# Embedding lookups, token mean and a three-layer MLP with sigmoid output

A Trainium2 kernel in Tile, and a series of changes to it. Each change is traced through the code, then its result is given.

The kernel walks batch tiles of 128 rows in 11 steps each. Small-table lookups become one-hot matrices on DVE, count matrices by matmuls on PE, and then matmuls of the counts with a three-term bf16 split of the tables, summed in `pg_tile` and reduced into a feature buffer `g`. Token rows are gathered by POOL into a ring and added up on DVE in PSUM, and finished features are transposed into `x_ring`, from which blocks of one to four tiles pass through the MLP on PE and ACT. `Program.record` compares the byte ranges of every SBUF or PSUM access with earlier ones and turns an overlap that needs ordering and is not yet ordered into a semaphore wait, and `emit` then issues everything in recorded order. Different columns of one PSUM bank do not overlap for `record`, so bank sharing between PE and DVE has to follow from other waits.

## The inputs

The reference program's inputs, by name, type and shape:

~~~text
r_token_idx: int32 [16384, 32]
r_mh1_idx: int32 [16384, 20]
r_mh2_idx: int32 [16384, 20]
r_mh3_idx: int32 [16384, 20]
r_oh1_idx: int32 [16384]
r_oh2_idx: int32 [16384]
r_oh3_idx: int32 [16384]
r_oh4_idx: int32 [16384]
L0_rec_word_emb: float32 [50000, 300]
L0_rec_emb_mh1: float32 [1000, 64]
L0_rec_emb_mh2: float32 [5000, 64]
L0_rec_emb_mh3: float32 [10000, 64]
L0_rec_emb_oh1: float32 [100, 64]
L0_rec_emb_oh2: float32 [50, 64]
L0_rec_emb_oh3: float32 [20, 64]
L0_rec_emb_oh4: float32 [1000, 64]
L0_rec_wide_mh1: float32 [1000, 1]
L0_rec_wide_mh2: float32 [5000, 1]
L0_rec_wide_mh3: float32 [10000, 1]
L0_rec_wide_oh1: float32 [100, 1]
L0_rec_wide_oh2: float32 [50, 1]
L0_rec_wide_oh3: float32 [20, 1]
L0_rec_wide_oh4: float32 [1000, 1]
L0_rec_W1: float32 [748, 1024]
L0_rec_b1: float32 [1024]
L0_rec_W2: float32 [1024, 512]
L0_rec_b2: float32 [512]
L0_rec_W3: float32 [512, 256]
L0_rec_b3: float32 [256]
L0_rec_Wd: float32 [256, 1]
L0_rec_bd: float32 [1]
~~~

## The kernel

This version passes the check below.

~~~python
from bisect import bisect
from contextlib import ExitStack
import concourse.bass as bass
import concourse.tile as tile
from concourse import mybir
from concourse.masks import make_identity
from concourse._compat import with_exitstack
F32 = mybir.dt.float32
BF16 = mybir.dt.bfloat16
FP8 = mybir.dt.float8e3
I32 = mybir.dt.int32
U32 = mybir.dt.uint32
U16 = mybir.dt.uint16
U8 = mybir.dt.uint8
SIZES = {F32: 4, I32: 4, U32: 4, BF16: 2, U16: 2, FP8: 1, U8: 1}
AF = mybir.ActivationFunctionType
ALU = mybir.AluOpType
AX = mybir.AxisListType
P = 128
N_TOK, TOK_D = 32, 300
N_MH, EMB = 20, 64
ROW = EMB + 1
D1, D2, D3 = 1024, 512, 256
TOK_GROUP = 2
TOK_LAG = 3
TOK_BUFS = 6
HOT_BUFS = 2
LEAD = 0.7
LANES = 8
WAKE = 27
EARLY = 3
BLOCK = 256
LAYER_TILES = 4
TWOS, ONES = 8, 4
SLOTS = 2 * LAYER_TILES
FRONT_STEPS = 24
FRONT_PACE = 2.0
TILE_STEPS = 10.4
TILE_STEPS_SUMS = 8.5
TILE_STEPS_LAST = 9.0
STORE_LAG = 2
H2_CHUNKS = (0, 1, 2, 4)
HALF = P // 2
UPPER = 256.0
COUNT = 64.0
N_SMALL = 3 * N_MH + 4
ONEHOT = 6
SPLIT = 7
PART = 3 * SPLIT
STEPS = -(-HALF // ONEHOT)
TABLE_PACE = 1.5
LAYER_TIME = 2.5
SMALL = ("e1", "o4", "e2", "e3", "o1", "o2", "o3")
WIDE_IN_FRONT = ("mh1", "mh3", "oh2", "oh4")
COLUMN = {f: k * ROW for k, f in enumerate(("e1", "e2", "e3", "o1", "o2", "o3", "o4"))}
TOK_AT = 7 * ROW
WIDE_AT = COLUMN["o4"]
G_COLS = TOK_AT + TOK_D
IDX_MH = N_TOK
IDX_COLS = N_TOK + N_SMALL
class Instruction:
    __slots__ = ("emit", "sequencer", "stream", "tick", "waits", "known", "signals", "value", "batch")
    def __init__(self, emit, sequencer, stream):
        self.emit, self.sequencer, self.stream = emit, sequencer, stream
        self.signals = False
        self.batch = [self]
    def knows(self, stream):
        return self.tick if stream == self.stream else self.known.get(stream, 0)
class Queue:
    def __init__(self, program, name, engine):
        self.program, self.name, self.engine = program, name, engine
    def __getattr__(self, method):
        def record(*args, **operands):
            aps = [x for x in args if isinstance(x, bass.AP)]
            named = {k: x for k, x in operands.items() if isinstance(x, bass.AP)}
            outs = [named.pop("out")] if "out" in named else [aps.pop(0)]
            call = getattr(self.engine, method)
            return self.program.record(
                lambda: call(*args, **operands), self.name, self.name, aps + list(named.values()), outs
            )
        return record
class Program:
    def __init__(self, tc):
        self.tc, self.nc = tc, tc.nc
        self.engines = {
            "PE": self.nc.tensor,
            "DVE": self.nc.vector,
            "ACT": self.nc.scalar,
            "POOL": self.nc.gpsimd,
            "SP": self.nc.sync,
        }
        self.tensor, self.vector, self.scalar, self.gpsimd = (
            Queue(self, name, self.engines[name]) for name in ("PE", "DVE", "ACT", "POOL")
        )
        self.streams, self.in_order, self.ticks, self.members = {}, [], [], []
        for name in ("PE", "DVE", "ACT", "POOL"):
            self.stream(name, True)
        self.known = {name: {} for name in self.engines}
        self.accesses, self.program = {}, []
        self.lanes = 0
        self.taken = {}
        self.work, self.borders = [0], []
    def stream(self, name, in_order=False):
        if name not in self.streams:
            self.streams[name] = len(self.in_order)
            self.in_order.append(in_order)
            self.ticks.append(0)
            self.members.append([])
        return self.streams[name]
    @staticmethod
    def region(ap):
        size = SIZES[ap.dtype]
        pitch = size_of(ap.tensor)
        at = int(ap.offset) * size
        p0, b0 = divmod(at, pitch)
        dims = [(int(step), int(n)) for step, n in ap.ap]
        span = sum((n - 1) * abs(step) for step, n in dims[1:])
        stripe = (0, 0, 0)
        free = [(step, n) for step, n in dims[1:] if n > 1]
        if len(free) > 1 and all(step > 0 for step, _ in free):
            outer = max(free)
            width = 1 + sum((n - 1) * step for step, n in free if (step, n) != outer)
            at = b0 % (outer[0] * size)
            if at + width * size <= outer[0] * size:
                stripe = (outer[0] * size, at, at + width * size)
        return p0, p0 + dims[0][1], b0, b0 + (span + 1) * size, stripe
    @staticmethod
    def apart(one, other):
        return one[0] == other[0] > 0 and (one[2] <= other[1] or other[2] <= one[1])
    @staticmethod
    def covers(one, other):
        return not one[0] or one[0] == other[0] and one[1] <= other[1] and other[2] <= one[2]
    def record(self, emit, sequencer, stream, reads, writes, clear=(), batch=None):
        ins = Instruction(emit, sequencer, self.stream(stream))
        if batch is not None:
            batch.append(ins)
            ins.batch = batch
        needed = {}
        def need(other):
            other = other.batch[-1]
            if other.batch is ins.batch:
                return
            if other.stream == ins.stream and stream == "PE":
                return
            best = needed.get(other.stream)
            if best is None or best.tick < other.tick:
                needed[other.stream] = other
        regions = [(self.region(ap), ap.tensor.name, False) for ap in reads if on_chip(ap)]
        regions += [(self.region(ap), ap.tensor.name, True) for ap in writes if on_chip(ap)]
        for (p0, p1, b0, b1, one), name, write in regions:
            for (q0, q1, c0, c1, two, wrote, _), other in self.accesses.get(name, {}).items():
                if (write or wrote) and p0 < q1 and q0 < p1 and b0 < c1 and c0 < b1:
                    if not self.apart(one, two):
                        need(other)
            if name in self.taken and not write and sequencer != "PE":
                banks, bank = self.taken.pop(name)
                banks.free.append(bank)
        for other in clear:
            need(other)
        known = self.known[sequencer]
        waits = [o for s, o in needed.items() if known.get(s, 0) < o.tick]
        waits = [
            o
            for o in waits
            if not any(d is not o and d.knows(o.stream) >= o.tick for d in waits)
        ]
        if waits:
            known = dict(known)
            for o in waits:
                for s, tick in o.known.items():
                    if known.get(s, 0) < tick:
                        known[s] = tick
                known[o.stream] = max(known.get(o.stream, 0), o.tick)
                o.signals = True
            self.known[sequencer] = known
        ins.waits = waits
        self.ticks[ins.stream] += 1
        ins.tick = self.ticks[ins.stream]
        ins.known = known
        self.members[ins.stream].append(ins)
        if stream == "PE":
            columns = columns_of(writes[0])
            passes = 4 if all(ap.dtype == F32 for ap in reads) else 1
            self.work.append(self.work[-1] + columns * passes)
        for region, name, write in regions:
            p0, p1, b0, b1, stripe = region
            held = self.accesses.setdefault(name, {})
            if write:
                for key in [
                    k
                    for k in held
                    if p0 <= k[0] and k[1] <= p1 and b0 <= k[2] and k[3] <= b1
                    and self.covers(stripe, k[4])
                ]:
                    if held[key] is not ins:
                        del held[key]
        for region, name, write in regions:
            self.accesses[name][(*region, write, ins.stream)] = ins
        self.program.append(ins)
        return ins
    def dma(self, queue, lane=None, **operands):
        name = "SP" if queue is self.nc.sync else "ACT"
        clear = ()
        if lane is None:
            lane = f"lane{self.lanes % LANES}"
            self.lanes += 1
            before = self.members[self.stream(lane)]
            clear = before[-1:]
        out, in_ = operands["out"], operands["in_"]
        return self.record(lambda: queue.dma_start(**operands), name, lane, [in_], [out], clear)
    def step_begins(self):
        self.borders.append(self.work[-1])
    def matmul_at(self, step):
        k = int(step)
        if not 1 <= k < len(self.borders):
            return ()
        begin = self.borders[k]
        length = (self.borders[k + 1] if k + 1 < len(self.borders) else 2 * begin - self.borders[k - 1]) - begin
        place = bisect(self.work, begin + (step - k) * length) - 1
        members = self.members[self.stream("PE")]
        return (members[min(max(place, 1), len(members)) - 1],)
    def gather(self, lane, out, table, index, batch, buffer, clear=()):
        def emit():
            return self.nc.gpsimd.indirect_dma_start(
                out=out,
                out_offset=None,
                in_=table,
                in_offset=bass.IndirectOffsetOnAxis(ap=index, axis=0),
            )
        ins = self.record(emit, "POOL", lane, [index], [out if batch else buffer], clear, batch)
        ins.waits.sort(key=lambda o: o not in clear)
        return ins
    def emit(self, last):
        semaphores = {}
        counts = [0] * len(self.in_order)
        def semaphore(s):
            if s not in semaphores:
                name = next(n for n, k in self.streams.items() if k == s)
                semaphores[s] = self.tc.alloc_semaphore(f"sem_{name}")
            return semaphores[s]
        for s, ordered in enumerate(self.in_order):
            if any(not ordered or i.signals for i in self.members[s]):
                semaphore(s)
        def wait(engine, waits):
            for k in range(0, len(waits), 2):
                ins = engine.wait_ge(semaphore(waits[k].stream), waits[k].value)
                for o in waits[k + 1 : k + 2]:
                    ins.wait_op(semaphore(o.stream), o.value, "sem-ge")
        with self.tc.tile_critical():
            for ins in self.program:
                engine, waits = self.engines[ins.sequencer], ins.waits
                wait(engine, waits[1:])
                made = ins.emit()
                for o in waits[:1]:
                    made.wait_op(semaphore(o.stream), o.value, "sem-ge")
                s = ins.stream
                if not self.in_order[s]:
                    counts[s] += 16
                    made.then_inc(semaphore(s), 16)
                elif ins.signals:
                    counts[s] += 1
                    made.then_inc(semaphore(s), 1)
                ins.value = counts[s]
                assert counts[s] < 32768
            wait(self.engines["SP"], last)
def columns_of(ap):
    n = 1
    for _, size in list(ap.ap)[1:]:
        n *= int(size)
    return n
def size_of(tensor):
    n = 1
    for d in list(tensor.shape)[1:]:
        n *= int(d)
    return n * SIZES[tensor.dtype]
def on_chip(ap):
    return ap.space in (bass.MemoryType.SB, bass.MemoryType.PSUM)
class Banks:
    def __init__(self, program, pool, shape, name, bufs):
        self.program = program
        self.free = [
            pool.tile(shape, F32, name=f"{name}{k}", tag=f"{name}{k}") for k in range(bufs)
        ]
    def next(self):
        if not self.free:
            self.flush()
        bank = self.free.pop(0)
        self.program.taken[bank.tensor.name] = (self, bank)
        return bank
class Ring:
    def __init__(self, pool, shape, dtype, name, bufs):
        self.all = [
            pool.tile(shape, dtype, name=f"{name}{k}", tag=f"{name}{k}") for k in range(bufs)
        ]
        self.used = 0
    def next(self):
        self.used += 1
        return self.all[(self.used - 1) % len(self.all)]
    @property
    def slot(self):
        return (self.used - 1) % len(self.all)
@with_exitstack
def kernel_body(
    ctx: ExitStack,
    tc: tile.TileContext,
    idx: bass.AP,
    word: bass.AP,
    mh1: bass.AP,
    mh2: bass.AP,
    mh3: bass.AP,
    oh1: bass.AP,
    oh2: bass.AP,
    oh3: bass.AP,
    oh4: bass.AP,
    w1: bass.AP,
    b1: bass.AP,
    w2: bass.AP,
    b2: bass.AP,
    w3: bass.AP,
    b3: bass.AP,
    wd: bass.AP,
    bd: bass.AP,
    out: bass.AP,
):
    nc = tc.nc
    B = out.shape[0]
    NSUB, N = BLOCK // P, LAYER_TILES * P
    M1, M2, M3 = D1 // P, D2 // P, D3 // P
    NK = 6
    tables = {"e1": mh1, "o4": oh4, "e2": mh2, "e3": mh3, "o1": oh1, "o2": oh2, "o3": oh3}
    slices, n_h = {}, 0
    for f in SMALL:
        n = -(-tables[f].shape[0] // P)
        slices[f] = (n_h, n_h + n)
        n_h += n
    program = Program(tc)
    core, nc = nc, program
    pool = ctx.enter_context(tc.tile_pool(name="sbuf", bufs=1))
    psum = ctx.enter_context(tc.tile_pool(name="psum", bufs=1, space=bass.MemoryType.PSUM))
    def tile_of(shape, dtype, name):
        return pool.tile(shape, dtype, name=name, tag=name)
    tokp = Ring(pool, [P, TOK_GROUP * TOK_D], F32, "tok_rows", TOK_BUFS)
    idxp = Ring(pool, [P, NSUB, N_TOK], I32, "it", 4)
    ix_tile = tile_of([P, 2, N_SMALL], I32, "ix")
    low_tile = tile_of([P, max(2 * N_SMALL, n_h)], I32, "low")
    keys_tile = tile_of([P, max(4 * N_SMALL, n_h)], BF16, "keys")
    scp = Ring(pool, [P, P, 2, 2], BF16, "sc", 2)
    ohp = Ring(pool, [P, 2 * ONEHOT, n_h], BF16, "hot", HOT_BUFS)
    cp = Ring(pool, [P, n_h, HALF], U16, "cnt", 2)
    gp = Ring(pool, [P, G_COLS], F32, "g", 3)
    wp = Ring(pool, [P, 1], F32, "wide", 2)
    x_ring = tile_of([P, SLOTS, NK, P], F32, "x")
    shared = {
        "even": x_ring.rearrange("p s k c -> p (s k c)")[:, (SLOTS - 2) * NK * P :],
        "odd": tile_of([P, max(M1 * N, PART * ROW)], F32, "odd"),
    }
    ps_h = Banks(program, psum, [P, 512], "ph", 2)
    ps_c = Banks(program, psum, [P, 2, 512], "pc", 2)
    pg_tile = psum.tile([P, 512], F32, name="pg", tag="pg")
    own = psum.tile([P, 512], F32, name="own", tag="own")
    chunk_rows = [
        [(0, 300, 428)],
        [(0, 428, 556)],
        [(0, 556, 684)],
        [(1, 684, 748), (1 + EMB, 0, TOK_D - 2 * P)],
        [(0, TOK_D - 2 * P, TOK_D - P)],
        [(0, TOK_D - P, TOK_D)],
    ]
    chunk_k = [max(at + b - a for at, a, b in rows) for rows in chunk_rows]
    chunk_at = [1, 1 + 2 * ROW, 1 + 4 * ROW, WIDE_AT, G_COLS - 2 * P, G_COLS - P]
    N_EARLY = 3
    def sync_dma(**operands):
        return program.dma(core.sync, **operands)
    ident = tile_of([P, P], F32, "ident")
    make_identity(nc, ident)
    ident_bf = tile_of([P, P], BF16, "ident_bf")
    nc.vector.tensor_copy(ident_bf, ident)
    scale = tile_of([P, NK], F32, "scale")
    nc.vector.memset(scale, 1.0)
    nc.vector.memset(scale[:, 0:1], 1.0 / N_MH)
    nc.vector.memset(scale[0:EMB, 1:2], 1.0 / N_MH)
    nc.vector.memset(scale[:, 4:6], 1.0 / N_TOK)
    nc.vector.tensor_reduce(scale[:, 3:4], ident[:, 0 : 1 + EMB], AX.X, ALU.add)
    nc.vector.tensor_scalar(
        scale[:, 3:4], scale[:, 3:4], 1.0 - 1.0 / N_TOK, 1.0 / N_TOK, op0=ALU.mult, op1=ALU.add
    )
    tok_sum = own[:, 128 : 128 + TOK_D]
    iota_i = low_tile[:, 0:n_h]
    nc.gpsimd.iota(iota_i, pattern=[[1, n_h]], base=0, channel_multiplier=0)
    iota_s = keys_tile[:, 0:n_h]
    nc.vector.tensor_copy(iota_s, iota_i)
    nc.vector.tensor_copy(own[:, 0 : n_h // 2], iota_s.bitcast(F32))
    iota = own[:, 0 : n_h // 2].bitcast(BF16)
    first = tile_of([P, 1, N_SMALL], I32, "first")
    lookups = [("e1", N_MH), ("e2", N_MH), ("e3", N_MH), ("o1", 1), ("o2", 1), ("o3", 1), ("o4", 1)]
    at = 0
    for f, n in lookups:
        nc.vector.memset(first[:, :, at : at + n], slices[f][0])
        at += n
    terms = tile_of([P, n_h, 3 * ROW], BF16, "terms")
    early_use = gp.all[-1]
    minus_count = early_use[:, 0 : P // 2].bitcast(BF16)
    nc.vector.tensor_single_scalar(minus_count, ident, -1.0 / COUNT, op=ALU.mult)
    zeros = early_use[:, P // 2 : P // 2 + ROW]
    nc.vector.memset(zeros, 0.0)
    def load_tables(part0, tag):
        raw = shared[tag][:, 0 : PART * ROW].rearrange("p (h d) -> p h d", d=ROW)
        for f in SMALL:
            table, (h0, h1) = tables[f], slices[f]
            full, rest = divmod(table.shape[0], P)
            a, b = max(h0, part0), min(h0 + full, part0 + PART)
            if a < b:
                sync_dma(
                    out=raw[:, a - part0 : b - part0, :],
                    in_=table[(a - h0) * P : (b - h0) * P, :].rearrange("(h p) d -> p h d", p=P),
                )
            if rest and part0 <= h0 + full < part0 + PART:
                sync_dma(out=raw[rest:P, h0 + full - part0, :], in_=zeros[rest:P, :])
                sync_dma(out=raw[0:rest, h0 + full - part0, :], in_=table[full * P :, :])
        return raw
    def convert_tables():
        tags = ("even", "odd")
        parts = range(0, n_h, PART)
        raws = [load_tables(parts[k], tags[k]) for k in range(2)]
        yield
        pieces = []
        for k, part0 in enumerate(parts):
            for at in range(part0, min(part0 + PART, n_h), SPLIT):
                pieces.append((k, at, min(at + SPLIT, part0 + PART, n_h)))
        def term(p, c):
            _, a, b = pieces[p]
            return terms[:, a:b, c * ROW : (c + 1) * ROW]
        def rows(p):
            k, a, b = pieces[p]
            return raws[k][:, a - parts[k] : b - parts[k], :]
        def make(p, c):
            if c == 0:
                nc.scalar.activation(term(p, 0), rows(p), AF.Copy, scale=COUNT)
                return
            _, a, b = pieces[p]
            left = ps_h.next()[:, 0 : (b - a) * ROW].rearrange("p (h d) -> p h d", d=ROW)
            nc.tensor.matmul(left, ident, rows(p), start=True, stop=False)
            for k in range(c):
                nc.tensor.matmul(left, minus_count, term(p, k), start=False, stop=(k == c - 1))
            nc.scalar.activation(term(p, c), left, AF.Copy, scale=COUNT)
        for step in range(len(pieces) + 2):
            for c in (2, 1, 0):
                if 0 <= step - c < len(pieces):
                    make(step - c, c)
            k, _, b = pieces[min(max(step - 2, 0), len(pieces) - 1)]
            if step >= 2 and b in parts and k + 2 < len(parts):
                raws.append(load_tables(parts[k + 2], tags[k % 2]))
            yield 1
    w1_sb = tile_of([P, NK, D1], F32, "w1_sb")
    w2_sb = tile_of([P, M1, D2], F32, "w2_sb")
    w3_sb = tile_of([P, M2, D3], F32, "w3_sb")
    wd_sb = tile_of([P, M3], F32, "wd_sb")
    b1_sb = tile_of([P, M1], F32, "b1_sb")
    b2_sb = tile_of([P, M2], F32, "b2_sb")
    b3_sb = tile_of([P, M3], F32, "b3_sb")
    bd_sb = tile_of([1, 1], F32, "bd_sb")
    def load_weights():
        nc.vector.memset(w1_sb[0:1, 3, :], 0.0)
        for k, rows in enumerate(chunk_rows):
            for at, a, b in rows:
                sync_dma(out=w1_sb[at : at + b - a, k, :], in_=w1[a:b, :])
        sync_dma(out=w2_sb, in_=w2.rearrange("(k p) m -> p k m", p=P))
        sync_dma(out=w3_sb, in_=w3.rearrange("(k p) m -> p k m", p=P))
        for sb, dram in ((wd_sb, wd), (b1_sb, b1), (b2_sb, b2), (b3_sb, b3), (bd_sb, bd)):
            sync_dma(out=sb, in_=dram)
    g_of = {}
    def features(t):
        if t not in g_of:
            g_of[t] = gp.next()
        return g_of[t]
    tiles_all = B // P
    n_groups = N_TOK // TOK_GROUP
    n_all = B // P * n_groups + TOK_LAG
    summed = set()
    token_indices = {}
    def add_up(t, q, rows):
        a, b = rows
        if q == 0:
            nc.vector.tensor_add(tok_sum, a, b)
        else:
            nc.vector.tensor_add(tok_sum, tok_sum, a)
            to = tok_sum
            if q == n_groups - 1:
                to = features(t)[:, TOK_AT:G_COLS]
                summed.add(t)
            nc.vector.tensor_add(to, tok_sum, b)
    def tokens():
        under_way = []
        for n in range(n_all):
            if n < n_all - TOK_LAG:
                t, q = divmod(n, n_groups)
                it = token_indices[t // NSUB][:, t % NSUB, :].bitcast(U32)
                tok_rows, batch = tokp.next(), []
                rows = []
                for r in range(TOK_GROUP):
                    j = q * TOK_GROUP + r
                    rows.append(tok_rows[:, r * TOK_D : (r + 1) * TOK_D])
                    at = (n + (r + 0.5) / TOK_GROUP - front) / pace + FRONT_STEPS
                    clear = program.matmul_at(at - LEAD) if n >= front else ()
                    program.gather(
                        f"gather{tokp.slot}", rows[-1], word, it[:, j : j + 1], batch, tok_rows, clear
                    )
                under_way.append((t, q, rows))
            if n >= TOK_LAG:
                add_up(*under_way.pop(0))
            yield 1
    def load_indices(blk):
        b0 = blk * BLOCK
        it = idxp.next()
        sync_dma(
            out=it, in_=idx[b0 : b0 + BLOCK, 0:N_TOK].rearrange("(s p) c -> p s c", p=P)
        )
        ix = ix_tile
        sync_dma(
            out=ix, in_=idx[b0 : b0 + BLOCK, IDX_MH:IDX_COLS].rearrange("(p f) c -> p f c", f=2)
        )
        token_indices[blk] = it
        return ix
    def lookup_keys(ix):
        low = low_tile[:, 0 : 2 * N_SMALL].rearrange("p (w c) -> p w c", w=2)
        nc.vector.tensor_single_scalar(low, ix, P - 1, op=ALU.bitwise_and)
        nc.vector.tensor_single_scalar(ix, ix, 7, op=ALU.logical_shift_right)
        keys = keys_tile[:, 0 : 4 * N_SMALL].rearrange("p (w c) -> p w c", w=2)
        view = keys.rearrange("p w (f c) -> p w f c", f=2)
        nc.vector.tensor_copy(view[:, 0], low)
        nc.vector.tensor_add(view[:, 1], ix, first.to_broadcast([P, 2, N_SMALL]))
        return keys
    def key_columns(keys):
        two = ps_c.next()
        pk = two[:, 0, 0:P].bitcast(BF16).rearrange("p (w c) -> p w c", w=2)
        for w in range(2):
            nc.tensor.transpose(pk[:, w, :], keys[:, w, :], ident_bf)
        sc = scp.next()
        def evict():
            nc.vector.tensor_copy(
                sc.rearrange("p c w d -> p w c d"), pk.unsqueeze(3).to_broadcast([P, 2, P, 2])
            )
        return sc, evict
    def one_hots(sc, s, i):
        b = i * ONEHOT
        rows = min(ONEHOT, HALF - b)
        hot = ohp.next()
        shape = [P, 2 * rows, n_h // 2, 2]
        at = s * HALF + b
        nc.vector.tensor_tensor(
            hot[:, 0 : 2 * rows, :].rearrange("p i (n d) -> p i n d", d=2),
            iota.rearrange("p (n d) -> p n d", d=2).unsqueeze(1).to_broadcast(shape),
            sc[:, at : at + rows].rearrange("p b w d -> p (b w) d").unsqueeze(2).to_broadcast(shape),
            ALU.is_equal,
        )
        upper = hot.rearrange("p (k w) n -> p k w n", w=2)[HALF:P, 0:rows, 0, 0:P]
        nc.scalar.activation(upper, upper, AF.Copy, scale=UPPER)
        return hot
    def counts(cnt, hot, i):
        b = i * ONEHOT
        rows = min(ONEHOT, HALF - b)
        n = rows // 2
        pc = ps_c.next()
        for k in range(rows):
            at = k % n * n_h
            nc.tensor.matmul(
                pc[:, k // n, at : at + n_h], hot[:, 2 * k, 0:P], hot[:, 2 * k + 1, :], start=True, stop=True
            )
        nc.scalar.activation(
            cnt[:, :, b : b + rows].rearrange("l h (g k) -> l h g k", g=2),
            pc[:, :, 0 : n * n_h].rearrange("l g (k h) -> l h g k", h=n_h),
            AF.Copy,
        )
    def field_columns(g, pair):
        a, b = COLUMN[pair[0]], COLUMN[pair[-1]]
        by_field = g[:, 0:TOK_AT].rearrange("p (f d) -> p f d", d=ROW)
        return by_field[:, a // ROW : b // ROW + 1 : max((b - a) // ROW, 1)]
    def small_sums(t, cnt):
        by_slice = cnt.bitcast(FP8)
        for i in (0, 2, 4, 6):
            pair = SMALL[i : i + 2]
            n = len(pair)
            pg = pg_tile[:, 0 : 2 * 3 * ROW].rearrange("p (f d) -> p f d", f=2)
            def evict(pair=pair, n=n, pg=pg):
                nc.vector.tensor_reduce(
                    field_columns(features(t), pair),
                    pg[:, 0:n, :].rearrange("p f (c d) -> p f d c", c=3),
                    AX.X,
                    ALU.add,
                )
            for j, f in enumerate(pair):
                h0, h1 = slices[f]
                for h in range(h0, h1):
                    nc.tensor.matmul(
                        pg[:, j, :], by_slice[:, h, :], terms[:, h, :], start=(h == h0), stop=(h == h1 - 1)
                    )
                    yield evict if f == pair[-1] and h == h1 - 1 else None
    def wide_term(g):
        wide = wp.next()
        nc.vector.tensor_reduce(
            wide,
            g[:, 2 * ROW - 1 : 8 * ROW - 1].rearrange("p (c d) -> p c d", d=2 * ROW)[:, :, 0:2],
            AX.XY,
            ALU.add,
        )
        nc.vector.tensor_add(g[:, WIDE_AT : WIDE_AT + 1], wide, g[:, 0:1])
    class Block:
        def __init__(self, first, n):
            self.first, self.n, self.missing = first, n * P, NK * n
            at = first % SLOTS
            self.x = x_ring[:, at : at + n]
        def transpose(self, t, ks):
            at = t - self.first
            g = features(t)
            n = 3
            banks = len(ks) // n
            if banks > 1:
                two = ps_c.next()
            else:
                two = ps_h.next()[:, 0 : n * P].unsqueeze(1)
            pt = two[:, :, 0 : n * P].rearrange("p a (c b) -> p a c b", c=n)
            for j, k in enumerate(ks):
                c = chunk_at[k]
                nc.tensor.transpose(pt[:, j // n, j % n, :], g[:, c : c + P], ident)
            self.missing -= len(ks)
            def evict():
                nc.vector.tensor_tensor(
                    self.x[:, at, ks[0] : ks[-1] + 1, :].rearrange("p (a c) b -> p a c b", a=banks),
                    pt,
                    scale[:, ks[0] : ks[-1] + 1]
                    .rearrange("p (a c) -> p a c", a=banks)
                    .unsqueeze(3)
                    .to_broadcast([P, banks, n, P]),
                    ALU.mult,
                )
            return evict
        def chunk(self, k):
            return self.x[: chunk_k[k], :, k, :]
        def wide(self):
            return self.x[0:1, :, 3, :]
    def early_part(block):
        part = []
        for pair in range(2):
            two = ps_c.next()
            part += [two[:, 0, :], two[:, 1, :]]
        part.append(pg_tile)
        for m, to in enumerate(part):
            for k in range(N_EARLY):
                nc.tensor.matmul(
                    to[:, 0 : block.n],
                    w1_sb[: chunk_k[k], k, m * P : (m + 1) * P],
                    block.chunk(k)[:, 0],
                    start=(k == 0),
                    stop=False,
                )
        return part
    pending, rows_out, stores = [], [], []
    def flush_rows():
        while rows_out:
            rows_out.pop(0)()
    def flush_stores(all_of_them=False):
        for entry in list(stores):
            entry[0] -= 1
            if all_of_them or entry[0] < 0:
                stores.remove(entry)
                entry[1]()
    def flush_outputs():
        while pending:
            pending.pop(0)()
    ps_h.flush = flush_outputs
    def N_of(src):
        return src.shape[-1] * (src.shape[1] if len(src.shape) == 3 else 1)
    def layer(dst, weights, bias, srcs, n_out, part=None):
        n = N_of(srcs[0])
        for m in range(n_out):
            if rows_out:
                if m:
                    flush_rows()
                else:
                    flush_outputs()
            begun = part is not None and m < len(part)
            ph = part[m] if begun else ps_h.next()
            for k, src in enumerate(srcs):
                if begun and k < N_EARLY:
                    continue
                if k == len(srcs) - 1:
                    flush_outputs()
                to = ph[:, 0:n]
                if len(src.shape) == 3:
                    to = to.rearrange("p (a b) -> p a b", b=P)
                nc.tensor.matmul(
                    to,
                    weights[: src.shape[0], k, m * P : (m + 1) * P],
                    src,
                    start=(k == 0),
                    stop=(k == len(srcs) - 1),
                )
                if k < len(srcs) - 1:
                    yield 1
            def evict(m=m, ph=ph):
                to, of = dst(m), ph[:, 0:n]
                if len(to.shape) == 3:
                    of = of.rearrange("p (a b) -> p a b", b=P)
                nc.scalar.activation(to, of, AF.Relu, bias=bias[:, m : m + 1])
            pending.append(evict)
            yield 1
    def mlp(block, part=None):
        n = block.n
        odd = shared["odd"].rearrange("p (m n) -> p m n", n=N)
        def h13(m):
            return odd[:, m, 0:n]
        def h2(m):
            return block.x[:, :, H2_CHUNKS[m], :]
        yield from layer(h13, w1_sb, b1_sb, [block.chunk(k) for k in range(NK)], M1, part)
        yield from layer(h2, w2_sb, b2_sb, [h13(k) for k in range(M1)], M2)
        flush_outputs()
        yield from layer(h13, w3_sb, b3_sb, [h2(k) for k in range(M2)], M3)
        def finish():
            po = ps_h.next()
            po = po[0:1, 0:n].rearrange("o (a b) -> o a b", b=P)
            y = block.wide()
            nc.tensor.matmul(po, ident[0:1, 0:1], y, start=True, stop=False)
            for k in range(M3):
                nc.tensor.matmul(
                    po,
                    wd_sb[:, k : k + 1],
                    h13(k).rearrange("p (a b) -> p a b", b=P),
                    start=False,
                    stop=(k == M3 - 1),
                )
            nc.scalar.activation(y, po, AF.Sigmoid, bias=bd_sb)
            b0 = block.first * P
            def store():
                sync_dma(out=out[b0 : b0 + n, :].rearrange("(a b) o -> o a b", b=P), in_=y)
            stores.append([STORE_LAG, store])
        rows_out.append(finish)
    class Paced:
        def __init__(self, gen, size=1):
            self.gen, self.size, self.done = gen, size, 0
        def to(self, size):
            while self.done < size:
                work = next(self.gen, self)
                if work is self:
                    return
                self.done += (work or 0) * self.size
        def finish(self):
            for _ in self.gen:
                pass
    n_of = {f: slices[f][1] - slices[f][0] for f in SMALL}
    sizes_of_pairs = [sum(n_of[f] for f in SMALL[i : i + 2]) for i in (0, 2, 4, 6)]
    large = -(-sizes_of_pairs[1] // 7)
    early_sums = {1: sizes_of_pairs[0], 9: sizes_of_pairs[2], **{i: large for i in range(3, 8)}}
    early_sums[8] = sizes_of_pairs[1] - 6 * large
    late_sums = {2: large, 10: sizes_of_pairs[3]}
    sums_done = [0]
    for i in range(STEPS):
        sums_done.append(min(sums_done[-1] + early_sums.get(i, 0) + late_sums.get(i, 0), n_h))
    later = []
    def run_sums(gen, n, step, due):
        for _ in range(n):
            evict = next(gen, None)
            if evict:
                later.append((due, evict))
    def flush(step):
        for entry in [e for e in later if e[0] <= step]:
            later.remove(entry)
            entry[1]()
    tiles = B // P
    n_steps = tiles * STEPS + WAKE
    mlp_work = NK * M1 + M1 * M2 + M2 * M3
    sizes = [LAYER_TILES] * ((tiles - 2 * TWOS - ONES) // LAYER_TILES) + [2] * TWOS + [1] * ONES
    ends = [n for k, size in enumerate(sizes) for n in [sum(sizes[: k + 1])] * size]
    block_of = {}
    front = FRONT_STEPS * FRONT_PACE
    pace = (n_all - front) / (n_steps - FRONT_STEPS)
    def tokens_by(step):
        return min(FRONT_PACE * step, front + pace * (step - FRONT_STEPS))
    def speed(step):
        left = n_steps - step
        return 1 / (TILE_STEPS if left > WAKE else TILE_STEPS_SUMS if left > STEPS + EARLY else TILE_STEPS_LAST)
    def start(block):
        layers = Paced(mlp(block), LAYER_TIME * block.n / P)
        layers.total = mlp_work * layers.size
        return layers
    def block_for(t):
        if t not in block_of:
            n = ends[t] - t
            block = Block(t, n)
            block_of.update({t + k: block for k in range(n)})
        return block_of[t]
    ix = load_indices(0)
    toks = Paced(tokens())
    tables_on_chip = convert_tables()
    next(tables_on_chip)
    tables_on_chip = Paced(tables_on_chip)
    sc, evict = key_columns(lookup_keys(ix))
    evict()
    hot = one_hots(sc, 0, 0)
    layers, cnt, sums, waiting, complete = None, None, None, [], []
    for step in range(n_steps):
        t, i = divmod(step, STEPS)
        program.step_begins()
        s = t % NSUB
        blk = t // NSUB + 1
        more = blk * NSUB < tiles
        if i == 0:
            sums = small_sums(t - 1, cnt) if 1 <= t <= tiles else None
            if t < tiles:
                if s == 0 and t:
                    sc = next_sc
                cnt = cp.next()
        if t < tiles:
            hot_now = hot
            if more and s == 0 and i == 0:
                ix = load_indices(blk)
            if more and s == 0 and i == 8:
                next_keys = lookup_keys(ix)
            if i < STEPS - 1:
                hot = one_hots(sc, s, i + 1)
            elif t + 1 < tiles:
                hot = one_hots(next_sc if s == NSUB - 1 else sc, (s + 1) % NSUB, 0)
            flush_outputs()
            counts(cnt, hot_now, i)
            tables_on_chip.to(TABLE_PACE * (step - 2))
            if t == 1 and i == STEPS - 1:
                load_weights()
        else:
            flush_outputs()
        if sums:
            run_sums(sums, early_sums.get(i, 0), step, step)
        outputs = list(rows_out)
        if waiting and step >= waiting[0][0]:
            _, k, ks = waiting[0]
            if k in summed or ks[0] < N_EARLY and k == tiles - 1:
                waiting.pop(0)
                block = block_for(k)
                later.append((step, block.transpose(k, ks)))
                if not block.missing:
                    complete.append(block)
                    completed = step
        if complete and layers is None and step > completed:
            layers, target = start(complete.pop(0)), 0
        toks.to(tokens_by(step + 1))
        if t < tiles and more and s == 1 and i == (5 if t > 1 else 9):
            next_sc, evict = key_columns(next_keys)
            later.append((step, evict))
        ahead = 0
        if sums:
            ahead = n_h * (i + 1) / STEPS - sums_done[i + 1]
        if layers:
            target += mlp_work * LAYER_TIME * speed(step)
            layers.to(target + ahead)
            if layers.done >= layers.total:
                layers.finish()
                target -= layers.total
                layers = start(complete.pop(0)) if complete else None
        if sums:
            run_sums(sums, late_sums.get(i, 0), step, step + 1)
        flush(step)
        if outputs and rows_out[: len(outputs)] == outputs:
            flush_rows()
        flush_stores()
        if i == 0 and 2 <= t <= tiles + 1:
            wide_term(features(t - 2))
            if t - 2 < tiles - 1:
                waiting.append((step + 2, t - 2, range(NK)))
            else:
                waiting.append((step + 1, t - 2, range(N_EARLY)))
                waiting.append((step + 2, t - 2, range(N_EARLY, NK)))
        if step == n_steps - EARLY:
            part = early_part(block_of[tiles - 1])
    while complete or layers:
        if layers:
            layers.finish()
        layers = Paced(mlp(complete.pop(0))) if complete else None
    flush_outputs()
    flush_rows()
    for _, k, ks in waiting:
        block = block_for(k)
        block.transpose(k, ks)()
    Paced(mlp(block, part)).finish()
    flush_outputs()
    flush_rows()
    flush_stores(True)
    program.emit([program.members[program.stream(f"lane{k}")][-1] for k in range(LANES)])
def kernel(**inputs):
    import numpy as np
    import concourse.bacc as bacc
    from concourse.bass_utils import run_bass_kernel_spmd
    a = {k: np.asarray(v) for k, v in inputs.items()}
    def w(name):
        return a["L0_rec_" + name]
    batch = a["r_token_idx"].shape[0]
    indices = [a["r_token_idx"], a["r_mh1_idx"], a["r_mh2_idx"], a["r_mh3_idx"]]
    indices += [a[f"r_oh{i}_idx"][:, None] for i in (1, 2, 3, 4)]
    laid = {"idx": np.concatenate(indices, axis=1), "word_emb": w("word_emb")}
    for t in ("mh1", "mh2", "mh3", "oh1", "oh2", "oh3", "oh4"):
        row = [w("emb_" + t), w("wide_" + t)]
        laid[t] = np.concatenate(row[::-1] if t in WIDE_IN_FRONT else row, axis=1)
    for i in (1, 2, 3):
        laid[f"W{i}"] = w(f"W{i}")
        laid[f"b{i}"] = w(f"b{i}").reshape(-1, P).T
    laid["Wd"] = w("Wd").reshape(-1, P).T
    laid["bd"] = w("bd").reshape(1, 1)
    nc = bacc.Bacc("TRN2", target_bir_lowering=False, num_devices=1)
    arrays, args = {}, []
    for name, x in laid.items():
        x = np.ascontiguousarray(x)
        arrays[f"in_{name}_dram"] = x
        args.append(
            nc.dram_tensor(
                f"in_{name}_dram", x.shape, mybir.dt.from_np(x.dtype), kind="ExternalInput"
            ).ap()
        )
    args.append(nc.dram_tensor("out_0_dram", (batch, 1), F32, kind="ExternalOutput").ap())
    with tile.TileContext(nc) as tc:
        kernel_body(tc, *args)
    r = run_bass_kernel_spmd(nc, [arrays], core_ids=[0])
    return r.results[0]["out_0_dram"]
~~~

## The check

Each version is built for the chip and then run in the instruction-level simulator with its race detector on. The run must end, and the outputs must be finite and agree with the reference within bounds. A version can fail by a data race (a PSUM bank conflict among them), a semaphore race, a deadlock, NaN or inf, wrong values, a read of memory that it has not written, or a refusal by the build. The simulator fills memory that was never written with NaN and refuses most reads of bytes that still belong to an earlier tile. Tile gives a tile its slot at its first write; tiles of one tag take their slots in the order in which the code first writes them, while other ready work may be reordered; a deadlock over slots is found when the kernel is built.

## Change 1, to the kernel above

This one passes the check and is taken as given; some later changes start from it.

~~~diff
--- before.py
+++ after.py
@@ -23,8 +23,8 @@
 D1, D2, D3 = 1024, 512, 256
 TOK_GROUP = 2
 TOK_LAG = 3
-TOK_BUFS = 6
-HOT_BUFS = 2
+TOK_BUFS = 5
+HOT_BUFS = 3
 LEAD = 0.7
 LANES = 8
 WAKE = 27
~~~

## Change 2, on top of change 1

~~~diff
--- before.py
+++ after.py
@@ -51,6 +51,7 @@
 TABLE_PACE = 1.5
 LAYER_TIME = 2.5
 SMALL = ("e1", "o4", "e2", "e3", "o1", "o2", "o3")
+GROUPS = (("e1", "o4"), ("e2", "e3"), ("o1", "o2", "o3"))
 WIDE_IN_FRONT = ("mh1", "mh3", "oh2", "oh4")
 COLUMN = {f: k * ROW for k, f in enumerate(("e1", "e2", "e3", "o1", "o2", "o3", "o4"))}
 TOK_AT = 7 * ROW
@@ -577,17 +578,21 @@
         return by_field[:, a // ROW : b // ROW + 1 : max((b - a) // ROW, 1)]
     def small_sums(t, cnt):
         by_slice = cnt.bitcast(FP8)
-        for i in (0, 2, 4, 6):
-            pair = SMALL[i : i + 2]
-            n = len(pair)
+        for fields in GROUPS:
+            pair = fields[:2]
             pg = pg_tile[:, 0 : 2 * 3 * ROW].rearrange("p (f d) -> p f d", f=2)
-            def evict(pair=pair, n=n, pg=pg):
+            last = pg_tile[:, 2 * 3 * ROW : 2 * 3 * ROW + ROW]
+            def evict(fields=fields, pair=pair, pg=pg, last=last):
+                g = features(t)
+                for f in fields[2:]:
+                    nc.vector.tensor_copy(g[:, COLUMN[f] : COLUMN[f] + ROW], last)
                 nc.vector.tensor_reduce(
-                    field_columns(features(t), pair),
-                    pg[:, 0:n, :].rearrange("p f (c d) -> p f d c", c=3),
+                    field_columns(g, pair),
+                    pg.rearrange("p f (c d) -> p f d c", c=3),
                     AX.X,
                     ALU.add,
                 )
+            work = []
             for j, f in enumerate(pair):
                 h0, h1 = slices[f]
                 for h in range(h0, h1):
@@ -747,14 +752,14 @@
             for _ in self.gen:
                 pass
     n_of = {f: slices[f][1] - slices[f][0] for f in SMALL}
-    sizes_of_pairs = [sum(n_of[f] for f in SMALL[i : i + 2]) for i in (0, 2, 4, 6)]
-    large = -(-sizes_of_pairs[1] // 7)
-    early_sums = {1: sizes_of_pairs[0], 9: sizes_of_pairs[2], **{i: large for i in range(3, 8)}}
-    early_sums[8] = sizes_of_pairs[1] - 6 * large
-    late_sums = {2: large, 10: sizes_of_pairs[3]}
+    n_sums = [sum(n_of[f] for f in fields[:2]) + 3 * sum(n_of[f] for f in fields[2:]) for fields in GROUPS]
+    large = -(-n_sums[1] // 7)
+    early_sums = {1: n_sums[0], **{i: large for i in range(3, 8)}, 10: n_sums[2]}
+    early_sums[8] = n_sums[1] - 6 * large
+    late_sums = {2: large}
     sums_done = [0]
     for i in range(STEPS):
-        sums_done.append(min(sums_done[-1] + early_sums.get(i, 0) + late_sums.get(i, 0), n_h))
+        sums_done.append(sums_done[-1] + early_sums.get(i, 0) + late_sums.get(i, 0))
     later = []
     def run_sums(gen, n, step, due):
         for _ in range(n):
@@ -846,7 +851,7 @@
             later.append((step, evict))
         ahead = 0
         if sums:
-            ahead = n_h * (i + 1) / STEPS - sums_done[i + 1]
+            ahead = sums_done[-1] * (i + 1) / STEPS - sums_done[i + 1]
         if layers:
             target += mlp_work * LAYER_TIME * speed(step)
             layers.to(target + ahead)
~~~

The change groups the small fields by `GROUPS`, has `evict` copy `last` into the `o3` columns, and recomputes the step counts from `n_sums`, while the matmul loop still walks `pair`. Two things are to be checked: whether the counts in `early_sums` and `late_sums` bring each `evict` out before the next group's matmuls, and whether matmuls write the `o3` sums into `last` before `evict` reads it.

`STEPS` is 11, so `i` runs from 0 to 10. `small_sums` yields once per slice of each pair. `n_sums[0]` and `n_sums[1]` equal those numbers, so the first `evict` comes out at `i` 1 and the second at `i` 8. At `i` 10 `n_sums[2]` exceeds the yields of `o1` and `o2` by three per slice of `o3`; `next(gen, None)` returns the `evict` and then `None`. The counts hold.

`last` is columns 390 to 454 of `pg_tile`. The matmul loop writes only `pg[:, j, :]` for `j` 0 and 1, columns 0 to 389, and `work` stays empty. The other writers, `early_part` and the `layer` that takes up its `part`, write the first 128 columns near the end. So the third `evict` of the first tile, at `t` 1, copies 65 columns that nothing has written.

That copy finds no PE access to its bytes, so it also lacks a wait for the matmuls in its bank. Its source is unwritten under every order of the engines, so the read of unwritten PSUM likely decides.

Verdict: it reads memory that it has not written, or goes out of bounds.

Result: the version read memory that it had not written, or went out of bounds.

~~~text
RuntimeError: Attempt to read data for psum tensor pg_91 (id: 5) accessed memory that's uninitialized
~~~

## Change 3, to the kernel above

This one passes the check and is taken as given; some later changes start from it.

~~~diff
--- before.py
+++ after.py
@@ -588,6 +588,7 @@
                     AX.X,
                     ALU.add,
                 )
+            work = []
             for j, f in enumerate(pair):
                 h0, h1 = slices[f]
                 for h in range(h0, h1):
@@ -846,7 +847,7 @@
             later.append((step, evict))
         ahead = 0
         if sums:
-            ahead = n_h * (i + 1) / STEPS - sums_done[i + 1]
+            ahead = sums_done[-1] * (i + 1) / STEPS - sums_done[i + 1]
         if layers:
             target += mlp_work * LAYER_TIME * speed(step)
             layers.to(target + ahead)
~~~

## Change 4, on top of change 3

~~~diff
--- before.py
+++ after.py
@@ -51,6 +51,7 @@
 TABLE_PACE = 1.5
 LAYER_TIME = 2.5
 SMALL = ("e1", "o4", "e2", "e3", "o1", "o2", "o3")
+GROUPS = (("e1", "o4"), ("e2", "e3"), ("o1", "o2", "o3"))
 WIDE_IN_FRONT = ("mh1", "mh3", "oh2", "oh4")
 COLUMN = {f: k * ROW for k, f in enumerate(("e1", "e2", "e3", "o1", "o2", "o3", "o4"))}
 TOK_AT = 7 * ROW
@@ -577,25 +578,36 @@
         return by_field[:, a // ROW : b // ROW + 1 : max((b - a) // ROW, 1)]
     def small_sums(t, cnt):
         by_slice = cnt.bitcast(FP8)
-        for i in (0, 2, 4, 6):
-            pair = SMALL[i : i + 2]
-            n = len(pair)
+        for fields in GROUPS:
+            pair = fields[:2]
             pg = pg_tile[:, 0 : 2 * 3 * ROW].rearrange("p (f d) -> p f d", f=2)
-            def evict(pair=pair, n=n, pg=pg):
+            last = pg_tile[:, 2 * 3 * ROW : 2 * 3 * ROW + ROW]
+            def evict(fields=fields, pair=pair, pg=pg, last=last):
+                g = features(t)
                 nc.vector.tensor_reduce(
-                    field_columns(features(t), pair),
-                    pg[:, 0:n, :].rearrange("p f (c d) -> p f d c", c=3),
+                    field_columns(g, pair),
+                    pg.rearrange("p f (c d) -> p f d c", c=3),
                     AX.X,
                     ALU.add,
                 )
+                for f in fields[2:]:
+                    nc.vector.tensor_copy(g[:, COLUMN[f] : COLUMN[f] + ROW], last)
             work = []
             for j, f in enumerate(pair):
                 h0, h1 = slices[f]
                 for h in range(h0, h1):
-                    nc.tensor.matmul(
-                        pg[:, j, :], by_slice[:, h, :], terms[:, h, :], start=(h == h0), stop=(h == h1 - 1)
-                    )
-                    yield evict if f == pair[-1] and h == h1 - 1 else None
+                    work.append((pg[:, j, :], h, terms[:, h, :], h == h0, h == h1 - 1))
+            for f in fields[2:]:
+                h0, h1 = slices[f]
+                parts = [(h, c) for h in range(h0, h1) for c in range(3)]
+                for h, c in parts:
+                    part = terms[:, h, c * ROW : (c + 1) * ROW]
+                    work.append((last, h, part, (h, c) == parts[0], (h, c) == parts[-1]))
+            left = len(work)
+            for to, h, rows, begin, end in work:
+                nc.tensor.matmul(to, by_slice[:, h, :], rows, start=begin, stop=end)
+                left -= 1
+                yield None if left else evict
     def wide_term(g):
         wide = wp.next()
         nc.vector.tensor_reduce(
@@ -748,14 +760,14 @@
             for _ in self.gen:
                 pass
     n_of = {f: slices[f][1] - slices[f][0] for f in SMALL}
-    sizes_of_pairs = [sum(n_of[f] for f in SMALL[i : i + 2]) for i in (0, 2, 4, 6)]
-    large = -(-sizes_of_pairs[1] // 7)
-    early_sums = {1: sizes_of_pairs[0], 9: sizes_of_pairs[2], **{i: large for i in range(3, 8)}}
-    early_sums[8] = sizes_of_pairs[1] - 6 * large
-    late_sums = {2: large, 10: sizes_of_pairs[3]}
+    n_sums = [sum(n_of[f] for f in fields[:2]) + 3 * sum(n_of[f] for f in fields[2:]) for fields in GROUPS]
+    large = -(-n_sums[1] // 7)
+    early_sums = {1: n_sums[0], **{i: large for i in range(3, 8)}, 10: n_sums[2]}
+    early_sums[8] = n_sums[1] - 6 * large
+    late_sums = {2: large}
     sums_done = [0]
     for i in range(STEPS):
-        sums_done.append(min(sums_done[-1] + early_sums.get(i, 0) + late_sums.get(i, 0), n_h))
+        sums_done.append(sums_done[-1] + early_sums.get(i, 0) + late_sums.get(i, 0))
     later = []
     def run_sums(gen, n, step, due):
         for _ in range(n):
~~~

The change sums the small fields in three groups, accumulates all three terms of `o3` directly in `last`, and copies `last` to `g` after the `tensor_reduce`. Two things are to be checked: whether the counts from `n_sums` match the yields of `small_sums`, and whether the `tensor_copy` from `last` finishes before PE next writes the bank of `pg_tile`, given that it follows the reduce.

Each entry of `work` gives one yield. `early_sums[1]` takes the `n_sums[0]` yields of the first group, `late_sums[2]` with `early_sums` 3 to 8 the second group, `early_sums[10]` the third. The counts match.

`record` compares bytes, not banks. The next tile's first matmul writes columns 0 to 194 and waits for the reduce, which DVE runs before the copy. Until the final tile, `counts` at `i` 1 has already waited for a later `one_hots`; at `t == tiles` there is no `counts`, and the copy's read is unordered. This fault is reached only there.

An earlier one lies in the first tile's third `evict`. The reduce reads columns 0 to 389 and waits only for the last `o2` matmul. Behind that matmul PE issues three matmuls per slice of `o3` into `last`, columns 390 to 454 of the same bank. Only the copy waits for them, and it stands behind the reduce. DVE's read and PE's writes are unordered, a collision whatever the bytes, by the Trainium skill's page "PSUM — Partial Sum Buffer".

Verdict: it fails with a data race.

Result: the version failed with a data race.

~~~text
PsumBankConflict: PSUM bank conflict (core 0): DVE READ(pg_91) and the earlier PE WRITE(pg_91) both use PSUM bank 6, partitions 0-31, and nothing orders them: the earlier instruction is PE instruction #372 and engine DVE is only synchronized with PE instructions through #369. Two engines may not access one 2048-byte PSUM bank within the same 32-partition quadrant at the same time, reads included and whether or not their bytes overlap (here partitions 0-127 on PE and 0-127 on DVE): the bank is one single-ported RAM per partition and the hardware does not arbitrate. On trn2 the NEFF runs to completion and NRT reports TRAINIUM_NC_ERROR_TYPE_PSUM_COLLISION (NRT_EXEC_COMPLETED_WITH_ERR, code 1004), a colliding read can return corrupted data and a colliding Activation or DVE write is mostly dropped; measured for every pairing of a PE write, an Activation read or write and a DVE read or write in one block, clean across quadrants and across banks. Order the two with a semaphore wait, or put them on different banks. (neuron-cc's scheduler fences such pairs, in a pass concourse does not run; Tile serializes the accesses to each PSUM bank.)
[cut]
~~~

## Change 5, on top of change 3

~~~diff
--- before.py
+++ after.py
@@ -51,6 +51,7 @@
 TABLE_PACE = 1.5
 LAYER_TIME = 2.5
 SMALL = ("e1", "o4", "e2", "e3", "o1", "o2", "o3")
+GROUPS = (("e1", "o4"), ("e2", "e3"), ("o1", "o2", "o3"))
 WIDE_IN_FRONT = ("mh1", "mh3", "oh2", "oh4")
 COLUMN = {f: k * ROW for k, f in enumerate(("e1", "e2", "e3", "o1", "o2", "o3", "o4"))}
 TOK_AT = 7 * ROW
@@ -577,14 +578,17 @@
         return by_field[:, a // ROW : b // ROW + 1 : max((b - a) // ROW, 1)]
     def small_sums(t, cnt):
         by_slice = cnt.bitcast(FP8)
-        for i in (0, 2, 4, 6):
-            pair = SMALL[i : i + 2]
-            n = len(pair)
+        for fields in GROUPS:
+            pair = fields[:2]
             pg = pg_tile[:, 0 : 2 * 3 * ROW].rearrange("p (f d) -> p f d", f=2)
-            def evict(pair=pair, n=n, pg=pg):
+            last = pg_tile[:, 2 * 3 * ROW : 2 * 3 * ROW + ROW]
+            def evict(fields=fields, pair=pair, pg=pg, last=last):
+                g = features(t)
+                for f in fields[2:]:
+                    nc.vector.tensor_copy(g[:, COLUMN[f] : COLUMN[f] + ROW], last)
                 nc.vector.tensor_reduce(
-                    field_columns(features(t), pair),
-                    pg[:, 0:n, :].rearrange("p f (c d) -> p f d c", c=3),
+                    field_columns(g, pair),
+                    pg.rearrange("p f (c d) -> p f d c", c=3),
                     AX.X,
                     ALU.add,
                 )
@@ -592,10 +596,18 @@
             for j, f in enumerate(pair):
                 h0, h1 = slices[f]
                 for h in range(h0, h1):
-                    nc.tensor.matmul(
-                        pg[:, j, :], by_slice[:, h, :], terms[:, h, :], start=(h == h0), stop=(h == h1 - 1)
-                    )
-                    yield evict if f == pair[-1] and h == h1 - 1 else None
+                    work.append((pg[:, j, :], h, terms[:, h, :], h == h0, h == h1 - 1))
+            for f in fields[2:]:
+                h0, h1 = slices[f]
+                parts = [(h, c) for h in range(h0, h1) for c in range(3)]
+                for h, c in parts:
+                    part = terms[:, h, c * ROW : (c + 1) * ROW]
+                    work.append((last, h, part, (h, c) == parts[0], (h, c) == parts[-1]))
+            left = len(work)
+            for to, h, rows, begin, end in work:
+                nc.tensor.matmul(to, by_slice[:, h, :], rows, start=begin, stop=end)
+                left -= 1
+                yield None if left else evict
     def wide_term(g):
         wide = wp.next()
         nc.vector.tensor_reduce(
@@ -748,14 +760,14 @@
             for _ in self.gen:
                 pass
     n_of = {f: slices[f][1] - slices[f][0] for f in SMALL}
-    sizes_of_pairs = [sum(n_of[f] for f in SMALL[i : i + 2]) for i in (0, 2, 4, 6)]
-    large = -(-sizes_of_pairs[1] // 7)
-    early_sums = {1: sizes_of_pairs[0], 9: sizes_of_pairs[2], **{i: large for i in range(3, 8)}}
-    early_sums[8] = sizes_of_pairs[1] - 6 * large
-    late_sums = {2: large, 10: sizes_of_pairs[3]}
+    n_sums = [sum(n_of[f] for f in fields[:2]) + 3 * sum(n_of[f] for f in fields[2:]) for fields in GROUPS]
+    large = -(-n_sums[1] // 7)
+    early_sums = {1: n_sums[0], **{i: large for i in range(3, 8)}, 10: n_sums[2]}
+    early_sums[8] = n_sums[1] - 6 * large
+    late_sums = {2: large}
     sums_done = [0]
     for i in range(STEPS):
-        sums_done.append(min(sums_done[-1] + early_sums.get(i, 0) + late_sums.get(i, 0), n_h))
+        sums_done.append(sums_done[-1] + early_sums.get(i, 0) + late_sums.get(i, 0))
     later = []
     def run_sums(gen, n, step, due):
         for _ in range(n):
~~~

The change sums the small fields in three groups, accumulates all three terms of `o3` directly in `last`, and copies `last` to `g` before the `tensor_reduce`. Two things are to be checked: whether the `start` matmul into `last` leaves the finished `pg` sums in the same bank intact, and whether `early_sums` and `late_sums` release each `evict` before the next group overwrites `pg_tile`.

`work` lists the matmuls into `pg[:, 0, :]`, then `pg[:, 1, :]`, then `last`: columns 0 to 194, 195 to 389 and 390 to 454 of one bank. A `start` matmul clears the written bits of the whole bank in the 32-partition quadrants that it writes, but no data, as the Trainium skill's page "PSUM — Partial Sum Buffer" states. When `last` starts, both sums in `pg` have had their final matmul, so no addition needs their bits any more. Within `last` only `parts[0]` starts and the rest add.

The generator yields once per entry of `work`, and the step counts equal those numbers. The `evict` calls are recorded at `i` 1, 8 and 10; the next group's first matmul comes at `i` 2, at 10, and at 1 of the next tile. That matmul writes columns 0 to 194 and waits for the reduce. After the last tile `early_part` writes columns 0 to 127 and waits for the reduce as well. In the third `evict` the copy waits for the final matmul into `last`. DVE's queue is strict FIFO, so the reduce starts after PE has left the bank, and the wait for the reduce covers the copy before it.

Verdict: it passes the check.

Result: the version passed the check.

## Change 6, on top of change 1

~~~diff
--- before.py
+++ after.py
@@ -24,7 +24,7 @@
 TOK_GROUP = 2
 TOK_LAG = 3
 TOK_BUFS = 5
-HOT_BUFS = 3
+HOT_BUFS = 2
 LEAD = 0.7
 LANES = 8
 WAKE = 27
~~~

The change returns the one-hot ring `ohp` to two buffers and leaves the token-row ring `tokp` at five. Two things are to be checked: whether `one_hots` waits for the `counts` matmuls that still read the `hot` buffer it reuses, and whether a gather into one of the five `tok_rows` buffers waits for the `add_up` that reads that buffer's earlier rows.

Each step records `one_hots` for the next step before `counts(cnt, hot_now, i)`. With two buffers it reuses the one whose `counts` was recorded one step earlier. Those matmuls read `hot[:, 2 * k, 0:P]` and `hot[:, 2 * k + 1, :]`. The `tensor_tensor` of `one_hots` writes overlapping bytes, so `record` finds the reads and DVE waits for the newest PE tick among them. Matmuls complete in program order, so that tick covers them all.

Group `n` of the gathers uses slot `n % 5`. Its `add_up` is recorded in iteration `n + 3`, and the next gathers into that slot in iteration `n + 5`, so the reads are on record. `batch` is empty at the first gather, which declares the whole `tok_rows` as written and waits for both rows' reads; the second follows on the POOL queue. The Trainium skill's page "DMA: Bandwidth & Descriptors" has such waits happen on the issuing sequencer before dispatch, so neither gather starts early. In return `add_up` waits on `other.batch[-1]`, all 32 increments of the pair.

Verdict: it passes the check.

Result: the version passed the check.

## Change 7, on top of change 5

~~~diff
--- before.py
+++ after.py
@@ -859,7 +859,7 @@
             later.append((step, evict))
         ahead = 0
         if sums:
-            ahead = sums_done[-1] * (i + 1) / STEPS - sums_done[i + 1]
+            ahead = n_h * (i + 1) / STEPS - sums_done[i + 1]
         if layers:
             target += mlp_work * LAYER_TIME * speed(step)
             layers.to(target + ahead)
~~~

The change computes `ahead` from `n_h` again, while `sums_done` counts the matmuls of the three-group `small_sums`. Two things are to be checked: whether `layers.to(target + ahead)` still has each block's layers read their `x_ring` slots before a later block's transposes are recorded into them, and whether every block in `complete` passes through `mlp` before the final `early_part` block is finished.

`sums_done[-1]` is `n_h` plus twice the slices of `o3`, so `ahead` falls slightly; `target` does not contain it. `mlp_work` is 48 + 32 + 8 = 88, or 880 units for a four-tile block, and `target` gains 220 / 10.4, about 21.15, per step: 42 steps. Where `summed` holds no tile back, a block's last transposes come at `i` 2 and its layers begin one step later, so the 42nd step falls on `i` 0. There `sums_done[1]` is 0 and `ahead` is `n_h / 11`, positive, so the block ends by then. `finish` and the store take three more steps. The first transposes into the same slots come five tiles, 55 steps, later, and `record` makes their write wait for the recorded reads. A two-tile block needs 21 steps and has 77. A tile that `summed` holds back also holds back those behind it in `waiting`. Its block may end at another `i`: `counts` puts three rows of `n_h` columns into a 512-column bank, so `n_h` is at most 170 and before `i` 10 `ahead` stays above -140, which adds at most seven steps; `i` 10 is followed by `i` 0.

After the step loop, `while complete or layers:` finishes the running generator and then each block left in `complete`. Only then is `Paced(mlp(block, part)).finish()` called. `ahead` is not read there, so no block is dropped.

Verdict: it passes the check.

Result: the version passed the check.

## Change 8, on top of change 5

~~~diff
--- before.py
+++ after.py
@@ -592,6 +592,8 @@
                     AX.X,
                     ALU.add,
                 )
+                for f in fields[2:]:
+                    nc.vector.tensor_copy(g[:, COLUMN[f] : COLUMN[f] + ROW], last)
             work = []
             for j, f in enumerate(pair):
                 h0, h1 = slices[f]
~~~

The change adds to `evict` a second `tensor_copy` of `last` into the `o3` columns of `g`, after the `tensor_reduce`. Two things are to be checked: whether `wide_term` and the transposes wait for the later write of those columns, and whether the later read of `last` ends before PE next writes the bank of `pg_tile`.

The second copy writes columns 325 to 389 of `g`, the bytes of the first, so `record` makes it wait for the first and keeps it as the newest write. `wide_term` reads column 389, and the transpose of chunk 2 reads columns 261 to 388. Both are recorded later, overlap these bytes and wait. This place holds.

The second copy reads `last`, columns 390 to 454 of `pg_tile`, behind the reduce. The next tile's first matmul writes columns 0 to 194 of the same bank. `record` compares byte ranges, so it waits for the reduce's read and not for the copy's. While `t < tiles`, `counts` at `i` 1 closes the gap, since it waits for a `one_hots` that DVE runs after the `evict`.

At `t == tiles` neither `one_hots` nor `counts` is recorded. The `evict` of tile `tiles - 2` was recorded at `i` 10 of the preceding eleven steps. At `i` 1 the `e1` matmul needs from DVE only the reduce's increment, and the copy comes after that increment. DVE's read and PE's write share the bank with nothing ordering them.

Verdict: it fails with a data race.

Result: the version failed with a data race.

~~~text
PsumBankConflict: PSUM bank conflict (core 0): PE WRITE(pg_91) and the earlier DVE READ(pg_91) both use PSUM bank 6, partitions 0-31, and nothing orders them: the earlier instruction is DVE instruction #6653 and engine PE is only synchronized with DVE instructions through #6652. Two engines may not access one 2048-byte PSUM bank within the same 32-partition quadrant at the same time, reads included and whether or not their bytes overlap (here partitions 0-127 on DVE and 0-127 on PE): the bank is one single-ported RAM per partition and the hardware does not arbitrate. On trn2 the NEFF runs to completion and NRT reports TRAINIUM_NC_ERROR_TYPE_PSUM_COLLISION (NRT_EXEC_COMPLETED_WITH_ERR, code 1004), a colliding read can return corrupted data and a colliding Activation or DVE write is mostly dropped; measured for every pairing of a PE write, an Activation read or write and a DVE read or write in one block, clean across quadrants and across banks. Order the two with a semaphore wait, or put them on different banks. (neuron-cc's scheduler fences such pairs, in a pass concourse does not run; Tile serializes the accesses to each PSUM bank.)
[cut]
~~~
